# A change to a kernel

A Trainium2 kernel in raw Bass. Each change is traced through the code before it is run; then its result is given, and at the end why.

## The inputs

The reference program's inputs, by name, type and shape:

~~~text
L0_attn_x: float32 [4, 1024, 128]
L0_attn_Wz0: float32 [128, 128]
L0_attn_bz0: float32 [128]
L0_attn_Wh0: float32 [128, 128]
L0_attn_bh0: float32 [128]
L0_attn_Wz1: float32 [128, 128]
L0_attn_bz1: float32 [128]
L0_attn_Wh1: float32 [128, 128]
L0_attn_bh1: float32 [128]
L0_ffn_slot_init: float32 [64, 128]
L0_ffn_w1: float32 [256, 64]
L0_ffn_b1: float32 [64]
L0_ffn_w2: float32 [64, 64]
L0_ffn_b2: float32 [64]
L0_ffn_tau: float32 [1]
L0_ffn_Wih: float32 [384, 128]
L0_ffn_Whh: float32 [384, 128]
L0_ffn_bih: float32 [384]
L0_ffn_bhh: float32 [384]
L0_ffn_wq: float32 [128, 32]
L0_ffn_bq: float32 [32]
L0_ffn_wk: float32 [128, 32]
L0_ffn_bk: float32 [32]
L0_ffn_wv: float32 [128, 128]
L0_ffn_bv: float32 [128]
L0_ffn_ln_g: float32 [128]
L0_ffn_ln_b: float32 [128]
L0_ffn_wvp: float32 [128, 128]
L0_ffn_bvp: float32 [128]
L0_ffn_wo: float32 [128, 128]
L0_ffn_bo: float32 [128]
L1_attn_Wq: float32 [128, 128]
L1_attn_bq: float32 [128]
L1_attn_Wk: float32 [128, 128]
L1_attn_bk: float32 [128]
L1_attn_Wv: float32 [128, 128]
L1_attn_bv: float32 [128]
L1_attn_Wo: float32 [128, 128]
L1_attn_bo: float32 [128]
L1_attn_sample_idx: int32 [35]
L1_ffn_gate_w: float32 [2, 128]
L1_ffn_w1: float32 [2, 128, 512]
L1_ffn_b1: float32 [2, 512]
L1_ffn_w2: float32 [2, 512, 128]
L1_ffn_b2: float32 [2, 128]
L1_ffn_sw1: float32 [128, 512]
L1_ffn_sb1: float32 [512]
L1_ffn_sw2: float32 [512, 128]
L1_ffn_sb2: float32 [128]
L2_attn_Wq: float32 [128, 1024]
L2_attn_bq: float32 [1024]
L2_attn_Wk: float32 [128, 1024]
L2_attn_bk: float32 [1024]
L2_attn_Wv: float32 [128, 1024]
L2_attn_bv: float32 [1024]
L2_attn_Wo: float32 [1024, 128]
L2_attn_bo: float32 [128]
L2_ffn_router_w: float32 [8, 128]
L2_ffn_w13: float32 [8, 128, 512]
L2_ffn_w2: float32 [8, 256, 128]
L3_attn_norm_w: float32 [128]
L3_attn_skip_w: float32 [256, 128]
L3_attn_in_w: float32 [256, 128]
L3_attn_conv_w: float32 [256, 1, 4]
L3_attn_conv_b: float32 [256]
L3_attn_wd1: float32 [64, 256]
L3_attn_wd2: float32 [256, 64]
L3_attn_wd2_b: float32 [256]
L3_attn_wb: float32 [16, 256]
L3_attn_wc: float32 [16, 256]
L3_attn_A_log: float32 [256, 16]
L3_attn_W_D: float32 [256]
L3_attn_out_w: float32 [128, 256]
L3_ffn_Wr: float32 [128, 8]
L3_ffn_br: float32 [8]
L3_ffn_W1: float32 [8, 128, 512]
L3_ffn_b1: float32 [8, 512]
L3_ffn_W2: float32 [8, 512, 128]
L3_ffn_b2: float32 [8, 128]
~~~

## The kernel

This version passes the check below. Parts that the changes do not touch are left out, as marked.

~~~python
import numpy as np
import concourse.bass as bass
from concourse import mybir
from contextlib import ExitStack
F32 = mybir.dt.float32
FR = mybir.dt.float32r
I32 = mybir.dt.int32
ALU = mybir.AluOpType
ACT = mybir.ActivationFunctionType
AX = mybir.AxisListType.X
FILL = -3.0e38
NB, L, D = 4, 1024, 128
T = NB * L
NT = T // 128
CH = 512
NCH = T // CH
GROUPS = [
# ... lines 18 to 38 left out
LAST = 8
def place():
    off, at, spans = 0, {}, []
# ... lines 42 to 65 left out
class Sig:
    def __init__(self, lent, keys):
        self.sem, first = lent
        self.keys, self.n = list(keys), 0
        self.place = {k: first + j + 1 for j, k in enumerate(self.keys)}
        assert len(self.place) == len(self.keys), "an event twice"
        lent[1] += len(self.keys)
    def __call__(self, key):
        assert self.keys[self.n] == key, (self.keys[self.n], key)
        self.n += 1
        return self.sem, 1
    def at(self, key):
        return self.sem, self.place[key]
# ... lines 79 to 81 left out
    def wait_ge(self, sem, n):
        if n > self.passed.get(id(sem), 0):
            self.eng.wait_ge(sem, n)
            self.passed[id(sem)] = n
class Arena:
    def __init__(self, mem, memr, size, at=0):
        self.mem, self.memr, self.size, self.o = mem, memr, size, at
    def __call__(self, cols, rows=128, dt=F32):
        assert self.o + cols <= self.size, ("arena", self.o + cols, self.size)
        v = (self.memr if dt == FR else self.mem)[0:rows, self.o:self.o + cols]
        self.o += cols
        return v.bitcast(dt) if dt == I32 else v
def g3(ap, n):
    return ap.rearrange("p (n k) -> p n k", n=n)
def spread(ap, k):
    return ap.unsqueeze(2).to_broadcast([ap.shape[0], ap.shape[1], k])
def ch(ap, i, k=CH):
    return ap[:, i * k:(i + 1) * k]
def tile(ap, i):
    return ap[:, i * 128:(i + 1) * 128]
# ... lines 102 to 108 left out
def build(nc, wp, xT_d, sidx_d, cs_d, vecs_d, out_d):
    at, spans, WN = place()
    ctx = ExitStack()
    lone = lambda n: ctx.enter_context(nc.semaphore(n))
    sem = Semaphores(lone)
    s_w = [lone(f"s_w{i}") for i in range(len(GROUPS))]
# ... lines 115 to 120 left out
    rows_d = nc.dram_tensor("rows", (NCH, 32, CH), F32).ap()
    base = (nc.sbuf_base + 63) // 64 * 64
    SMN = 512
    TN = (nc.sbuf_usable_end - base) // 4 - WN - 2 * T - SMN - 64
    mem = {}
    for name, n in (("W", WN), ("XT", T), ("XK", T), ("SM", SMN), ("TMP", TN)):
        mem[name] = nc.alloc_sbuf_tensor_at(name, [128, n], F32, offset=base)
# ... lines 128 to 130 left out
    W = mem["W"]
    XT, XK, SM = mem["XT"][:, :], mem["XK"][:, :], mem["SM"][:, :]
    PSALL = nc.alloc_psum_tensor("ps", [128, 4096], F32)[:, :]
    PS = [PSALL[:, i * 512:(i + 1) * 512] for i in range(8)]
    def w(name):
        r, o, c = at[name]
        return W[0:r, o:o + c]
    arena = lambda: Arena(mem["TMP"], mem["TMPr"], TN)
    arena_xk = lambda: Arena(mem["XK"], mem["XKr"], T)
# ... lines 140 to 146 left out
    turn = lambda out, x, ident: nc.tensor.transpose(out, x, ident)
# ... lines 148 to 151 left out
    acopy = lambda o, a: nc.scalar.copy(o, a)
    copy = lambda o, a: nc.vector.tensor_copy(o, a)
    tt = lambda o, a, b, op: nc.vector.tensor_tensor(o, a, b, op)
# ... lines 155 to 157 left out
    gtt = lambda o, a, b, op: nc.gpsimd.tensor_tensor(o, a, b, op)
    minus = lambda o, a, h: tt(o, a, h.bitcast(F32), ALU.subtract)
# ... lines 160 to 173 left out
        def pool(e):
            nc.gpsimd.drain().then_inc(s_fence, 1)
            e.wait_ge(s_fence, 4 * n)
        return dict(pe=pe, dve=dve, act=scalar, pool=pool, n=n)
    XP = 4096 + 256
    xh_all, xl_all = mem["TMPr"][:, XP:XP + T], mem["TMPr"][:, XP + T:XP + 2 * T]
    LN_SRC = lambda k: XK if k == 5 else XT
    LN_ROUTE = {5: ("rwT", 3)}
    LN_ALONE = [k for k in (1, 2, 3, 4, 5, 8) if k <= LAST]
    ln_plans = {}
    for k in LN_ALONE:
        p = ln_plans[k] = [("centre", (k, 0)), ("centre", (k, 1))]
        for i in range(NCH):
            if i + 2 < NCH:
                p.append(("centre", (k, i + 2)))
            p.append(("norm", (k, i)))
# ... lines 190 to 193 left out
            if k in LN_ROUTE and i > 1:
                p.append(("route", (k, i - 2)))
        if k < 8:
            p.append(("back", (k, 7)))
        if k in LN_ROUTE:
            p += [("route", (k, 6)), ("route", (k, 7))]
    ln_all = [x for k in LN_ALONE for x in ln_plans[k]]
    ln_cen = Sig(sem("ln_centred"), of(ln_all, "centre"))
    ln_sq = Sig(sem("ln_squares"), of(ln_all, "norm"))
    ln_sd = Sig(sem("ln_deviation"), of(ln_all, "norm"))
    ln_rs = Sig(sem("ln_reciprocal"), of(ln_all, "norm"))
    ln_xk = Sig(sem("ln_normed"), of(ln_all, "norm"))
# ... lines 206 to 210 left out
    ln_lg = Sig(sem("ln_logits"), of(ln_all, "route"))
    def layernorm(k):
        ar = arena()
        junk = [ar(512) for _ in range(2)]
        ss, rs, sd = SM[:, 0:32], SM[:, 32:64], SM[:, 480:512]
        src, plan = LN_SRC(k), ln_plans[k]
        last, routed = k == 8 or k == LAST, k in LN_ROUTE
        if last:
            plan = [(s, a) for s, a in plan if s in ("centre", "norm")]
        pc, pt = PS[0:4], PS[4:7]
        q4 = lambda ap, i: ap[:, 4 * i:4 * i + 4]
        def pe(e):
            for step, (_, i) in plan:
# ... lines 224 to 229 left out
                elif step == "back":
# ... lines 231 to 233 left out
                    for j in range(4):
                        r = turn(tile(pt[i % 3], j), tile(XK, 4 * i + j), w("ident"))
                    r.then_inc(*ln_tr((k, i)))
                elif step == "route":
                    name, g = LN_ROUTE[k]
                    e.wait_ge(*ln_xa.at((k, i)))
                    e.wait_ge(s_w[g], 16)
                    for c in range(4 * i, 4 * i + 4):
                        r = mm(PS[7][:, c * 8:c * 8 + 8], tile(XT, c), w(name))
# ... lines 243 to 248 stand in the diff
                    for j in range(4):
                        c = 4 * i + j
# ... lines 251 to 254 left out
                elif step == "back" and routed:
                    e.wait_ge(*ln_tr.at((k, i)))
                    acopy(ch(XT, i), pt[i % 3]).then_inc(*ln_xa((k, i)))
        def dve(e):
            for step, (_, i) in plan:
                if step == "norm":
# ... lines 261 to 263 left out
                    tt(g3(ch(XK, i), 4), g3(pc[i % 4], 4), spread(q4(rs, i), 128), ALU.mult).then_inc(*ln_xk((k, i)))
                elif step == "back" and routed:
                    x, h, l = ch(XT, i), ch(xh_all, i), ch(xl_all, i)
                    e.wait_ge(*ln_xa.at((k, i)))
                    copy(h, x).then_inc(*ln_xh((k, i)))
                    e.wait_ge(*ln_xh.at((k, i)))
                    minus(l, x, h).then_inc(*ln_xl((k, i)))
                elif step == "back":
                    e.wait_ge(*ln_tr.at((k, i)))
                    copy(ch(XT, i), pt[i % 3]).then_inc(*ln_xv((k, i)))
        def sync(e):
            if last:
                for i in range(NCH):
# ... lines 277 to 283 stand in the diff
        Ba, Bz, Bs, Bg, Bh = ([ar(512) for _ in range(3)] for _ in range(5))
        nb, bh5 = SM[:, 64:66], SM[:, 66:68]
# ... lines 286 to 298 left out
        before = lambda p, n: seq[p - n]
        def pe(e):
            e.wait_ge(s_w[0], 16)
            for p, (l, i) in enumerate(seq):
# ... lines 303 to 306 left out
                if p >= 4:
                    e.wait_ge(*sg.at(before(p, 4)))
                    e.wait_ge(*gg.at(before(p, 4)))
# ... lines 310 to 312 left out
        def scalar(e):
            e.wait_ge(s_w[0], 16)
            e.wait_ge(*bias.at("bh5"))
            for p, (l, i) in enumerate(seq):
                pz, ph = PS[2 * (p % 4)], PS[2 * (p % 4) + 1]
                e.wait_ge(*zh.at((l, i)))
                if p >= 3:
                    e.wait_ge(*hs.at(before(p, 3)))
# ... lines 321 to 323 left out
        def dve(e):
            nc.vector.memset(eps, 1e-5).then_inc(s_eps, 1)
            nc.vector.memset(power, -0.5).then_inc(s_eps, 1)
            e.wait_ge(s_w[0], 16)
# ... lines 328 to 330 left out
            for p, (l, i) in enumerate(seq):
                a, z, s, g = Ba[p % 3], Bz[p % 3], Bs[p % 3], Bg[p % 3]
                e.wait_ge(*sg.at((l, i)))
                if p >= 3:
                    e.wait_ge(*hs.at(before(p, 3)))
# ... lines 336 to 341 left out
                if l == 0:
                    h = ch(H1, i)
                    first = H1[:, i * 512 - 1:i * 512] if i % 2 else 0.5
                else:
                    h = Bh[i % 3]
                    first = Bh[(i - 1) % 3][:, 511:512] if i % 2 else 0.5
# ... lines 348 to 350 left out
        def pool(e):
            for i in range(NCH):
                e.wait_ge(*hs.at((1, i)))
                gtt(ch(XT, i), ch(XT, i), Bh[i % 3], ALU.add).then_inc(*added(i))
        return dict(pe=pe, dve=dve, act=scalar, pool=pool)
    def stage2():
        ar = arena()
# ... lines 358 to 375 left out
        ident = w("ident")
# ... lines 377 to 388 left out
        top, sub, ex, rep, neq, kept = (Sig(sem("s2_" + n), range(NCH)) for n in ("top8", "shifted", "exp", "replaced", "taken", "kept"))
# ... lines 390 to 515 left out
        def dve(e):
# ... lines 517 to 583 left out
            s3, p3 = g3(sc, 4), g3(PS[2][0:64, 0:256], 4)
# ... lines 585 to 612 left out
        def pool(e):
            for i in range(NCH):
                e.wait_ge(*ex.at(i))
                e.wait_ge(*neq.at(i))
                gtt(c4(E, i), c4(E, i), c4(R, i), ALU.mult).then_inc(*kept(i))
        return dict(pe=pe, dve=dve, act=scalar, pool=pool)
    def stage3():
        ar = arena()
        NU = 560
        hm, hmT, ident, ones = w("hm"), w("hmT"), w("ident"), w("ones")
# ... lines 623 to 634 left out
        ar.o = mark
# ... lines 636 to 702 left out
        plan_b1, plan_b2, plan = [], [], []
        kv0 = keys_values(0)
        for _ in range(4):
# ... lines 706 to 764 left out
        def bank_free(e, s, a):
            before = bank3[s, a][1]
# ... lines 767 to 851 left out
        def unit_pe(e, step, u):
            b, j = divmod(u, 5)
            if step == "score":
# ... lines 855 to 858 left out
                kh, kl = KTs[b % 2]
# ... lines 860 to 960 left out
        def side_dve(e, step, a):
# ... lines 962 to 974 left out
            elif step == "hot":
# ... lines 976 to 978 left out
                k, before = hot_of[step, a]
# ... lines 980 to 996 left out
            elif step == "uhot":
                b, i, j = a
                k, before = hot_of[step, a]
# ... lines 1000 to 1107 left out
        def pool(e):
            nc.gpsimd.dma_start(sidx, sidx_d.partition_broadcast(128)).then_inc(s_idx, 16)
            for step, a in plan_b1 + plan_b2:
                side_pool(e, step, a)
            fence_a["pool"](e)
            for step, a in plan:
                side_pool(e, step, a)
        fence_a = fence()
        return dict(pe=pe, dve=dve, act=scalar, pool=pool)
    def stage4():
        ar, ax = arena(), arena_xk()
# ... lines 1119 to 1131 left out
        plan, second, pend = [("x", 0), ("choose", 0)], [], []
# ... lines 1133 to 1158 left out
        high, low = Sig(sem("s4_high"), order), Sig(sem("s4_low"), order)
# ... lines 1160 to 1252 left out
        def pool(e):
            for step, a in plan:
                if step == "choose":
                    xl, (h0x, l0x, h1x, l1x) = xb[a % 2][1], mb[a % 2]
                    e.wait_ge(*ch_mask.at(a))
                    e.wait_ge(*x_low.at(a))
                    if a >= 2:
                        e.wait_ge(*up_pe.at((a - 2, 7)))
                    gtt(l1x, xl.bitcast(F32), mask, ALU.mult).then_inc(*l1(a))
                    e.wait_ge(*l1.at(a))
                    gtt(l0x, xl.bitcast(F32), l1x.bitcast(F32), ALU.subtract).then_inc(*l0(a))
        return dict(pe=pe, dve=dve, act=scalar, pool=pool)
    def stage5():
        ar = arena()
# ... lines 1267 to 1275 left out
        co, ident = w("coss"), w("ident")
# ... lines 1277 to 1307 left out
        plan = [("weights", 0), ("x", (0, 0)), ("x", (0, 1))]
# ... lines 1309 to 1346 left out
        st = of(plan, "state")
# ... lines 1348 to 1356 left out
        def bank_free(e, s, a):
            before = bank2[s, a][1]
# ... lines 1359 to 1452 left out
        def scalar(e):
            e.wait_ge(s_w[3], 16)
            for step, a in plan:
# ... lines 1456 to 1461 left out
                elif step == "query" and a[1] < 2:
# ... lines 1463 to 1467 left out
                    for r in (0, 64):
                        last = act(q[r:r + 64, :], p[r0:r0 + 64, :], ACT.Relu, bias=bb[r0:r0 + 64, :])
# ... lines 1470 to 1477 left out
                elif step == "state":
                    k, before = sbuf_of[a]
# ... lines 1480 to 1489 left out
        def dve(e):
# ... lines 1491 to 1494 left out
            for step, a in plan:
# ... lines 1496 to 1512 left out
                elif step == "query" and a[1] > 1:
# ... lines 1514 to 1518 left out
                    for r in (0, 64):
                        last = ts(q[r:r + 64, :], p[r0:r0 + 64, :], bb[r0:r0 + 64, :], 0.0, ALU.add, ALU.max)
                    last.then_inc(*q_dve(a))
                elif step == "value":
# ... lines 1523 to 1527 left out
                    tt(v5(sets[m % 2][4])[:, c, :, 0:64], g3(bank(step, a)[:, 256:512], 4), g3(bvr[:, o:o + 256], 4), ALU.add).then_inc(*v_dve(a))
# ... lines 1529 to 1533 left out
                elif step == "out":
# ... lines 1535 to 1543 left out
                    tt(g3(ch(Ok, c, 256), 4), o4[:, :, 0:64], spread(dn, 64), ALU.mult).then_inc(*o_out(a))
                elif step == "oturn":
                    m, h = a
                    e.wait_ge(*t_act.at(a))
                    minus(ch(OT[1], h), PS[7], ch(OT[0], h)).then_inc(*t_dve(a))
# ... lines 1549 to 1557 left out
                elif step == "wo":
# ... lines 1559 to 1561 left out
                    copy(Wo[0], x).then_inc(*wo_dve((a, "high")))
                    e.wait_ge(*wo_dve.at((a, "high")))
                    minus(Wo[1], x, Wo[0]).then_inc(*wo_dve((a, "low")))
        def pool(e):
            e.wait_ge(s_cs, 16)
            for step, a in plan:
                if step == "query":
                    m, h = a
                    i = its[m][2]
                    Qr, Qe = sets[m % 2][0:2]
                    e.wait_ge(*(q_act if h < 2 else q_dve).at(a))
                    set_free(e, m)
                    gtt(ch(Qe, h), ch(Qr, h), ch(CS, i), ALU.mult).then_inc(*q_pool(a))
        def sync(e):
            e.wait_ge(s_fence, 4 * begun)
            nc.sync.dma_start(CS, cs_d).then_inc(s_cs, 16)
            nc.sync.dma_start(bvr, vecs_d[1:2, :].partition_broadcast(128)).then_inc(s_bv, 16)
        begun = fences[0]
# ... lines 1580 to 1592 stand in the diff
        def down(a):
            _, e, i, c = a
            if c == (nd - 1 if e == 0 else 0):
                plan.append(("gate", (k, e, i)))
            plan.append(("down", a))
        for e in range(8):
            for i in range(NCH):
                for c in range(nd):
                    a = (k, e, i, c)
                    plan.append(("up", a))
                    second.append(a)
                    if len(second) > 1:
# ... lines 1605 to 1614 stand in the diff
                            plan.append(("split", (k, i + 2)))
                    if len(pend) > ahead - 1:
                        down(pend.pop(0))
                    if e == 1 and i == 0 and c == 0:
                        plan.append(("row", (k, NCH - 1)))
                if i == 1 and e + 1 < 8:
                    plan.append(("weights", (k, e + 1)))
# ... lines 1622 to 1626 left out
    moe_plans = {k: moe_plan(k) for k in MOE if k <= LAST}
    moe_all = [x for k in moe_plans for x in moe_plans[k]]
    moe_on = [k for k in MOE if k <= LAST]
# ... lines 1630 to 1642 stand in the diff
    mo_up = Sig(sem("moe_up"), mo_ups)
    mo_up2 = Sig(sem("moe_up_second"), [a for a in mo_ups if a[0] == 6])
    mo_silu = Sig(sem("moe_silu"), [a for a in mo_ups if a[0] == 6])
# ... lines 1646 to 1651 left out
    mo_nb = Sig(sem("moe_bias_negated"), ("nb",))
    mo_down = Sig(sem("moe_down"), of(moe_all, "down"))
    gates = of(moe_all, "gate")
# ... lines 1655 to 1671 stand in the diff
            pairs = [(PS[1], PS[2]), (PS[3], PS[4]), (PS[5], PS[6])]
            po, rb, rt = [PS[7]], None, ax
        else:
# ... lines 1675 to 1682 stand in the diff
            kh, kl = wb[x % 2]
            e.wait_ge(s_w[g], 16)
            if x >= 2:
                e.wait_ge(*mo_down.at((k, x - 2, NCH - 1, nd - 1)))
            u, d = up_w[:, x * nu * 128:(x + 1) * nu * 128], dn_w[:, x * nd * 128:(x + 1) * nd * 128]
            copy(kh[:, 0:nu * 128], u)
            copy(kh[:, nu * 128:], d).then_inc(*me_w((k, x, "high")))
            e.wait_ge(*me_w.at((k, x, "high")))
            minus(kl[:, 0:nu * 128], u, kh[:, 0:nu * 128])
            minus(kl[:, nu * 128:], d, kh[:, nu * 128:]).then_inc(*me_w((k, x, "low")))
        def front(e):
            at_ = lambda name: mr_dve.at((k, name))
            sig = lambda name: mr_dve((k, name))
            nc.vector.memset(pr, FILL)
            if k == 6:
                nc.vector.memset(rp, FILL).then_inc(*sig("fill"))
                e.wait_ge(*ln_lg.at((5, 7)))
                copy(LG, PS[7][:, 0:256]).then_inc(*sig("logits"))
            else:
                nc.vector.memset(g3(msk, 8)[:, :, 1:8], 1.0)
                nc.vector.memset(g3(msk, 8)[:, :, 0:1], 0.0).then_inc(*sig("fill"))
                tt(l3, l3, w("brr").unsqueeze(1).to_broadcast([128, NT, 8]), ALU.add).then_inc(*sig("logits"))
            e.wait_ge(*at_("logits"))
# ... lines 1706 to 1711 stand in the diff
            nc.vector.reciprocal(s, s).then_inc(*sig("reciprocal"))
            e.wait_ge(*at_("reciprocal"))
            e.wait_ge(*at_("fill"))
            tt(p3, l3, spread(s, 8), ALU.mult).then_inc(*sig("probs"))
# ... lines 1716 to 1722 stand in the diff
                    e.wait_ge(*mr_dve.at((k, b - 1, BATCH[k][2].split()[-1])))
                for c in range(8):
                    last = nc.vector.max(V8[:, c * 8:c * 8 + 8], pb[:, c, :])
                last.then_inc(*sig("top"))
                e.wait_ge(*at_("top"))
                if k == 6:
                    stt(sb2, v3[:, :, 0], 1e-6, v3[:, :, 1], ALU.add, ALU.add).then_inc(*sig("pair"))
                    e.wait_ge(*at_("pair"))
                    nc.vector.reciprocal(sb2, sb2).then_inc(*sig("pair_reciprocal"))
                    copy(g3(rp, 8)[:, :, 0:2], v3[:, :, 0:2]).then_inc(*sig("first"))
                else:
                    nc.vector.tensor_tensor_scan(cum, msk, V8, 0.0, ALU.mult, ALU.add).then_inc(*sig("cum"))
                    e.wait_ge(*at_("cum"))
                    ts(cum, cum, 0.8, None, ALU.is_lt).then_inc(*sig("below"))
                    e.wait_ge(*at_("below"))
                    nc.vector.memset(c3[:, :, 0:1], 1.0).then_inc(*sig("always"))
                    e.wait_ge(*at_("always"))
                    tt(rp, V8, cum, ALU.mult).then_inc(*sig("kept_probs"))
            elif r == 1:
                if k == 6:
                    e.wait_ge(*at_("first"))
                else:
                    e.wait_ge(*at_("kept_probs"))
                    ts(cum, cum, -FILL, FILL, ALU.mult, ALU.add).then_inc(*sig("fill"))
                    e.wait_ge(*at_("fill"))
                    tt(rp, rp, cum, ALU.add).then_inc(*sig("kept_or_fill"))
                    e.wait_ge(*at_("kept_or_fill"))
                for c in range(8):
                    last = nc.vector.match_replace(R[:, c * 16:c * 16 + 16], rp[:, c * 8:c * 8 + 8],
                                                   pr[:, (8 * b + c) * 16:(8 * b + c) * 16 + 16], FILL)
                last.then_inc(*sig("replaced"))
            else:
                e.wait_ge(*at_("replaced"))
                tt(wk, r3, pb, ALU.not_equal).then_inc(*sig("taken"))
                e.wait_ge(*at_("taken"))
                tt(wk, wk, pb, ALU.mult).then_inc(*sig("kept"))
# ... lines 1759 to 1764 stand in the diff
        plan = moe_plans[k]
        order, gorder = of(plan, "up"), of(plan, "gate")
        nth, gth = {a: j for j, a in enumerate(order)}, {a: j for j, a in enumerate(gorder)}
# ... lines 1768 to 1771 left out
        bank0 = turns([(s, a) for s, a in plan if s in ("gate", "row")], 1)
        low = lambda a: (mo_lpool if k == 6 and odd(a) else mo_ldve).at(a)
        nB1 = SM[:, 340:372]
        unit = lambda a: slice(4 * a[1] + a[3], 4 * a[1] + a[3] + 1)
# ... lines 1776 to 1782 stand in the diff
                    i = a[1]
# ... lines 1784 to 1803 stand in the diff
                            e.wait_ge(*mo_prod.at(back(a, 3)))
                        pg, pu = pairs[nth[a] % 3]
                        mm3(pg, (tile(wh, c), tile(wl, c)), xs).then_inc(*mo_up(a))
                        mm3(pu, (tile(wh, 2 + c), tile(wl, 2 + c)), xs).then_inc(*mo_up2(a))
                    else:
                        if nth[a] >= 5:
                            e.wait_ge(*low(back(a, 5)))
                        mm3(ups[nth[a] % 5], (tile(wh, c), tile(wl, c)), xs).then_inc(*mo_up(a))
                elif step == "down":
                    _, x, i, c = a
                    wh, wl = wb[x % 2]
                    q = gth[k, x, i]
                    e.wait_ge(*low(a))
                    if k == 6:
                        e.wait_ge(*mr_dve.at((k, "logits")))
                    if c == 0 and q >= len(po):
                        e.wait_ge(*mg_out.at(gback((k, x, i), len(po))))
                    mm3(po[q % len(po)], (tile(wh, nu + c), tile(wl, nu + c)), hb[nth[a] % NH], c == 0, c == nd - 1).then_inc(*mo_down(a))
        def scalar(e):
            for step, a in plan:
                if step == "split":
                    acopy(ch(xh_all, a[1]), ch(XT, a[1])).then_inc(*m8_xh(a[1]))
                elif step == "front":
                    e.wait_ge(*mr_dve.at((k, "shifted")))
# ... lines 1828 to 1835 stand in the diff
                        e.wait_ge(*mg_out.at(gback(a, 2)))
                    acopy(gb[gth[a] % 2], PS[0]).then_inc(*mg_act(a))
# ... lines 1838 to 1847 left out
                elif step == "parts" and k == 6:
# ... lines 1849 to 1851 left out
                    acopy(hb[nth[a] % NH][0], fb[nth[a] % 3]).then_inc(*mo_high(a))
                elif step == "parts" and a[3] < 3:
                    e.wait_ge(*mo_high.at(a))
                    e.wait_ge(*mo_nb.at("nb"))
                    if nth[a] >= 4:
                        e.wait_ge(*low(back(a, 4)))
                    act(rb[nth[a] % 4], hb[nth[a] % NH][0].bitcast(F32), ACT.Identity, bias=nB1[:, unit(a)]).then_inc(*mo_qact(a))
# ... lines 1859 to 1865 stand in the diff
            for step, a in plan:
                if step == "front":
# ... lines 1868 to 1877 stand in the diff
                    if nth[a] >= 3:
                        e.wait_ge(*low(back(a, 3)))
                    tt(fb[nth[a] % 3], pairs[nth[a] % 3][1], sb[nth[a] % 2], ALU.mult).then_inc(*mo_prod(a))
                elif step == "parts" and k == 8:
                    if a[3] == 3:
                        e.wait_ge(*mo_high.at(a))
                        if nth[a] >= 4:
                            e.wait_ge(*low(back(a, 4)))
# ... lines 1886 to 1889 left out
                    stt(hb[nth[a] % NH][1], ups[nth[a] % 5], nB1[:, unit(a)], rb[nth[a] % 4], ALU.max, ALU.subtract).then_inc(*mo_ldve(a))
                elif step == "parts" and not odd(a):
                    h, l = hb[nth[a] % NH]
                    e.wait_ge(*mo_high.at(a))
                    minus(l, fb[nth[a] % 3], h).then_inc(*mo_ldve(a))
                elif step == "down" and a[3] == nd - 1:
# ... lines 1896 to 1899 left out
                    e.wait_ge(*mg_act.at(g))
# ... lines 1901 to 1904 left out
                    else:
                        stt(v, o, B2[:, x:x + 1], gt, ALU.add, ALU.mult).then_inc(*mg_out(g))
# ... lines 1907 to 1921 stand in the diff
                    gtt(l, fb[nth[a] % 3], h.bitcast(F32), ALU.subtract).then_inc(*mo_lpool(a))
                elif step == "down" and a[3] == nd - 1:
                    _, x, i, c = a
                    g, y = (k, x, i), ch(XT, i)
                    e.wait_ge(*mg_out.at(g))
                    if x:
                        e.wait_ge(*mg_add.at((k, x - 1, i)))
                    gtt(y, y, vb[gth[g] % 2], ALU.add).then_inc(*mg_add(g))
        return dict(pe=pe, dve=dve, act=scalar, pool=pool)
    def stage6():
        return moe_stage(6)
    Wtap = w("w13")[:, 0:1024]
    def scan_stage():
# ... lines 1935 to 1941 stand in the diff
        Bb, Ub, Hb, Cb = ([ar(512) for _ in range(n)] for n in (4, 6, 4, 4))
        Cr = [ar(512) for _ in range(2)]
        pC, pn, Ab, Yp, pr = PS[1], PS[2], (PS[0], PS[3], PS[4]), PS[5:7], PS[7]
        skT, cb = w("skT"), SM[:, 328:330]
        Bw = [ar(512, 32), ar(512, 32)]
        BCs = [ar(512, 64, FR), ar(512, 64, FR)]
        s2 = ar(32, 64, FR)
# ... lines 1949 to 1954 left out
        def prepare(i):
            yield [("open", (i, 0))]
            yield [("gate", (i, 0)), ("conv", (i, 0))]
            yield [("conv_out", (i, 0))]
            yield [("shut", (i, 0)), ("open", (i, 1))]
            yield [("gate", (i, 1)), ("conv", (i, 1))]
# ... lines 1961 to 1968 left out
        NORM = {6: ("centre", "square", "root", "norm", "back", "rows", "back2", "rows2"),
                7: ("centre", "square", "root", "norm", "back", "rows", "logits")}
# ... lines 1971 to 1977 stand in the diff
        nxt = None
        for g in range(-2, GN + 1):
# ... lines 1980 to 1995 left out
            if nxt is not None and g % 16 != 0:
                plan += next(nxt, [])
            i, j = divmod(g, 16)
            if 1 <= i < NCH and 2 <= j < 9:
                plan.append(norm(7, i - 1)[j - 2])
            if g >= 0 and i + 2 < NCH and j >= 9:
                plan += norm(6, i + 2)[j - 9:j - 8] if j < 15 else norm(6, i + 2)[6:8]
        plan.append(("result", NCH - 1))
        plan += norm(7, NCH - 1)
# ... lines 2005 to 2020 left out
        read = lambda g, x: (hc_pool if by_pool(g) else hc_dve).at((g, x))
        c_act = Sig(sem("s7_carried"), [(g, e) for g, e in GE if g // 16 % 2 == 0])
        n_cen, n_sq, n_x = (Sig(sem("s7_norm_" + n), of(plan, p)) for n, p in (("centred", "centre"), ("squares", "square"), ("normed", "norm")))
        n_va, n_rt, n_tr = (Sig(sem("s7_norm_" + n), of(plan, p)) for n, p in (("variance", "root"), ("root", "root"), ("turned", "back")))
        n_xa, n_tr2, n_xk = (Sig(sem("s7_norm_" + n), of(plan, p)) for n, p in (("rows", "rows"), ("turned2", "back2"), ("rows2", "rows2")))
# ... lines 2026 to 2035 left out
        before = turns(takers, 1)
        let_go = {"skip": gt_dve, "conv": ev_act, "rank": rk_dve, "bc": bc_dve, "delta": ab_act, "output": res_dve}
        bank = lambda s, a: pr
        def bank_free(e, s, a):
            last = before[s, a][1]
# ... lines 2041 to 2045 left out
        def pe(e):
            e.wait_ge(s_w[5], 16)
            for step, a in plan:
                if step == "centre":
                    n, i = a
                    last = norm_let_go[a]
# ... lines 2052 to 2063 left out
                        r = turn(tile(pn, j), tile(x, j), w("ident"))
# ... lines 2065 to 2077 left out
                        r = turn(tile(pn, j), tile(x, j), w("ident"))
# ... lines 2079 to 2112 left out
                elif step == "read" and not by_pool(a):
# ... lines 2114 to 2119 left out
                    mm(pC, s2[:, 16 + n:17 + n].to_broadcast([64, 128]), BC).then_inc(*c_pe(a))
                elif step == "tail":
                    i, n = divmod(a, 16)
                    for x in range(2):
# ... lines 2124 to 2126 left out
                        mm(Yp[x], w("ident"), Cb[(2 * a + x) % 4], n == 0, n == 15).then_inc(*y_pe((a, x)))
# ... lines 2128 to 2133 left out
        def carry(e, g, x):
            if g >= 0 and g // 16 % 2 == 0:
                j = x * 16 + g % 16
                e.wait_ge(*h_dve.at((g, x)))
                acopy(car[:, j:j + 1], Hb[(2 * g + x) % 4][:, 511:512]).then_inc(*c_act((g, x)))
        def scalar(e):
            e.wait_ge(s_w[5], 16)
            act(negA, w("Alog"), ACT.Exp).then_inc(*s_aexp("A"))
            e.wait_ge(*const.at("A"))
            for step, a in plan:
# ... lines 2144 to 2151 left out
                elif step == "norm":
# ... lines 2153 to 2160 left out
                elif step == "rows":
                    e.wait_ge(*n_tr.at(a))
                    acopy(ch(XT, a[1]), pn).then_inc(*n_xa(a))
                elif step == "logits":
# ... lines 2165 to 2170 stand in the diff
                elif step == "open":
                    i, x = a
                    sk = ch(sets[i % 2][0], x)
# ... lines 2174 to 2176 left out
                elif step == "conv_out":
# ... lines 2178 to 2180 left out
                    act(ch(sets[i % 2][1], x), pr, ACT.Tanh, scale=0.5, bias=cb[:, x:x + 1]).then_inc(*xt_act(a))
                    if i:
                        e.wait_ge(*dl_dve.at(i - 1))
                    act(ch(ev, x), pr, ACT.Identity, scale=0.5, bias=cb[:, x:x + 1]).then_inc(*ev_act(a))
# ... lines 2185 to 2194 left out
                elif step == "bc_out":
# ... lines 2196 to 2198 left out
                    acopy(Bw[a % 2], bank("bc", a)[0:32, :]).then_inc(*raw_act(a))
# ... lines 2200 to 2209 left out
        def dve(e):
            ts(cb, w("convb"), 0.5, None, ALU.mult).then_inc(*const("bias"))
            copy(s2, w("ss2")).then_inc(*const("select"))
# ... lines 2213 to 2215 left out
            tt(g3(Wtap, 4), g3(Wtap, 4), w("inT").unsqueeze(1).to_broadcast([128, 4, 256]), ALU.mult).then_inc(*taps("taps"))
            for step, a in plan:
                if step == "gate":
# ... lines 2219 to 2227 left out
                elif step == "rank_out":
# ... lines 2229 to 2231 left out
                    copy(d1, bank("rank", a)[0:64, :]).then_inc(*rk_dve(a))
                elif step == "bc_out":
# ... lines 2234 to 2236 left out
                    copy(BC[0:32, :], p[0:32, :]).then_inc(*bh_dve(a))
                    e.wait_ge(*bh_dve.at(a))
                    e.wait_ge(*raw_act.at(a))
                    minus(BC[32:64, :], p[0:32, :], BC[0:32, :]).then_inc(*bc_dve(a))
# ... lines 2241 to 2250 left out
                elif step == "body":
                    i, n = divmod(a, 16)
                    for x in range(2):
                        q, j = 2 * a + x, x * 16 + n
                        first = 0.0 if i % 2 == 0 else car[:, j:j + 1]
# ... lines 2256 to 2263 left out
                        nc.vector.tensor_tensor_scan(Hb[q % 4], Ab[q % 3], Ub[q % 6], first, ALU.mult, ALU.add).then_inc(*h_dve((a, x)))
# ... lines 2265 to 2286 left out
        def pool(e):
            e.wait_ge(s_eps, 2)
            for step, a in plan:
                if step == "root":
                    n, i = a
                    r = root(i) if n == 6 else root(i)[:, 0:4]
                    e.wait_ge(*n_sq.at(a))
                    if n == 6:
                        nc.gpsimd.tensor_scalar(r[:, 4:8], q4(ss, i), 1 + 1e-5, 1e-10, ALU.mult, ALU.add)
# ... lines 2296 to 2301 stand in the diff
                    gtt(dx, dl, xs, ALU.mult).then_inc(*dx_pool(a))
                elif step == "head":
                    i, n = divmod(a, 16)
                    dx = sets[i % 2][3]
                    e.wait_ge(s_row_in[a % 4], 16 * (a // 4 + 1))
                    e.wait_ge(*dx_pool.at(i))
                    for x in range(2):
                        q = 2 * a + x
                        if q >= 6:
                            e.wait_ge(*h_dve.at(GE[q - 6]))
                        gtt(Ub[q % 6], ch(dx, x), Bb[a % 4], ALU.mult).then_inc(*u_pool((a, x)))
                elif step == "body" and by_pool(a):
                    k = pool_turn[a]
                    e.wait_ge(s_row_c[k % 2], 16 * (k // 2 + 1))
                    for x in range(2):
                        q = 2 * a + x
                        e.wait_ge(*h_dve.at((a, x)))
                        if a >= 2:
                            e.wait_ge(*y_pe.at((a - 2, x)))
                        gtt(Cb[q % 4], Cr[k % 2], Hb[q % 4], ALU.mult).then_inc(*hc_pool((a, x)))
        def sync(e):
            e.wait_ge(*me_w.at((6, 7, "low")))
# ... lines 2324 to 2339 left out
        return dict(pe=pe, dve=dve, act=scalar, pool=pool, sync=sync)
# ... lines 2341 to 2348 left out
    weights = lambda g: nc.sync.dma_start(W[:, spans[g][0]:spans[g][1]], wp[:, src[g]:src[g] + spans[g][1] - spans[g][0]])
    def late_weights(n):
        def sync(e):
            e.wait_ge(s_fence, 4 * n)
            for g in (1, 2, 3):
                e.wait_ge(s_w[g], 16)
            weights(LATE).then_inc(s_w[LATE], 16)
# ... lines 2356 to 2359 left out
    for k in range(1, LAST + 1):
        s = stages[k - 1]()
        for part in (s if isinstance(s, list) else [s]):
# ... lines 2363 to 2372 left out
        for part in parts:
# ... lines 2374 to 2378 left out
        for part in parts:
# ... lines 2380 to 2384 left out
        for part in parts:
# ... lines 2386 to 2390 left out
        for part in parts:
# ... lines 2392 to 2401 left out
        for part in parts:
# ... lines 2403 to 2505 left out
~~~

## The check

Each version is built for the chip and then run in the instruction-level simulator with its race detector on. The run must end, and the outputs must be finite and agree with the reference within bounds. A version can fail by a data race, a semaphore race, a deadlock, NaN or inf, wrong values, a read of memory that it has not written, or a refusal by the build. The simulator fills memory that was never written with NaN and refuses most reads of bytes that still belong to an earlier tile.

## Change 1, to the kernel above

~~~diff
--- before.py
+++ after.py
@@ -243,6 +243,8 @@
                     r.then_inc(*ln_lg((k, i)))
         def scalar(e):
             e.wait_ge(s_eps, 1)
+            if k == 5:
+                first_weights_high(e, 6)
             for step, (_, i) in plan:
                 if step == "norm":
                     e.wait_ge(*ln_cen.at((k, i)))
@@ -277,7 +279,10 @@
                     e.wait_ge(*ln_xk.at((k, i)))
                     nc.sync.dma_start(out_d.rearrange("b (n p) d -> p (b n) d", p=128)[:, 4 * i:4 * i + 4, :],
                                       g3(ch(XK, i), 4)).then_inc(s_out, 16)
-        return dict(pe=pe, dve=dve, act=scalar, sync=sync)
+        def pool(e):
+            if k == 5:
+                first_weights_low(e, 6)
+        return dict(pe=pe, dve=dve, act=scalar, pool=pool, sync=sync)
     def stage1():
         ar = arena()
         H1 = ar(T)
@@ -1580,13 +1585,15 @@
         return dict(pe=pe, dve=dve, act=scalar, pool=pool, sync=sync)
     MOE = {6: dict(nu=4, nd=2, ahead=3, g=4), 8: dict(nu=4, nd=4, ahead=4, g=6)}
     FRONT = "logits max shifted sum reciprocal probs".split()
-    BATCH = {6: ("top pair pair_reciprocal first", "replaced", "taken kept scaled"),
-             8: ("top cum below always kept_probs", "fill kept_or_fill replaced", "taken kept")}
+    BATCH = {6: ("top pair pair_reciprocal first", "replaced", "taken kept scaled high low"),
+             8: ("top cum below always kept_probs", "fill kept_or_fill replaced", "taken kept high low")}
     LG = mem["TMP"][:, TN - 256:TN]
+    first_w = {6: (768, w("w13")[:, 0:512], w("w2e")[:, 0:256]), 8: (1024, w("W1")[:, 0:512], w("W2")[:, 0:512])}
+    first_wb = {k: [mem["TMPr"][:, TN - 256 - j * n:TN - 256 - (j - 1) * n] for j in (2, 1)] for k, (n, u, d) in first_w.items()}
     def moe_plan(k):
         nd, ahead = MOE[k]["nd"], MOE[k]["ahead"]
         plan, second, pend = [], [], []
-        part = {6: (0, 1, 1), 8: (0, 1, 2)}[k]
+        part, start = {6: (0, 1, 1), 8: (0, 1, 2)}[k], {6: (2, 2, 2), 8: (2, 3, 4)}[k]
         if k == 8:
             plan += [("split", (k, 0)), ("split", (k, 1))]
         plan.append(("front", k))
@@ -1605,10 +1612,13 @@
                         pend.append(second.pop(0))
                         plan.append(("parts", pend[-1]))
                     if e == 0:
-                        b = 0 if i == 0 else (i + 1) // 2 if i % 2 else None
-                        if b is not None and b < 4:
-                            plan += [("route", (k, b, r)) for r in range(3) if part[r] == c]
-                        j = i * nd + c - (nd + 1)
+                        u = i * nd + c
+                        if u == 1:
+                            plan.append(("probs", k))
+                        plan += [("route", (k, 0, r)) for r in range(3) if start[r] == u]
+                        if i and i % 2 == 0:
+                            plan += [("route", (k, i // 2, r)) for r in range(3) if part[r] == c]
+                        j = u - (nd + 1)
                         if j >= 0 and j % nd == 0:
                             plan.append(("row", (k, j // nd)))
                         if k == 8 and c == 1 and i + 2 < NCH:
@@ -1630,13 +1640,16 @@
     mr_keys = []
     for st, a in moe_all:
         if st == "front":
-            mr_keys += [(a, "fill")] + [(a, n) for n in FRONT]
+            mr_keys += [(a, n) for n in ["fill"] + FRONT[:3]]
+        elif st == "probs":
+            mr_keys += [(a, n) for n in FRONT[3:]]
         elif st == "route":
             mr_keys += [(a[0], a[1], n) for n in BATCH[a[0]][a[2]].split()]
     mr_dve = Sig(sem("moe_route"), mr_keys)
     mr_act = Sig(sem("moe_route_exp"), moe_on)
     mr_zero = Sig(sem("moe_rows_zeroed"), moe_on)
-    me_w = Sig(sem("moe_weights"), [(k, e, s) for k in moe_on for e in range(8) for s in ("high", "low")])
+    me_w = Sig(sem("moe_weights"), [(k, e, s) for k in moe_on for e in range(1, 8) for s in ("high", "low")])
+    mf_high, mf_low = (Sig(sem("moe_first_weights_" + n), moe_on) for n in ("high", "low"))
     me_sel = Sig(sem("moe_select"), moe_on)
     odd = lambda a: a[3] % 2 == 1
     mo_ups = of(moe_all, "up")
@@ -1655,17 +1668,29 @@
     mg_pe, mg_act = (Sig(sem("moe_gate_" + n), gates) for n in ("pe", "act"))
     mg_out, mg_add = (Sig(sem("moe_" + n), gates) for n in ("gated", "added"))
     rows = of(moe_all, "row")
-    mw_pe, mw_act, mw_dve = (Sig(sem("moe_row_" + n), rows) for n in ("pe", "high", "low"))
+    mw_pe, mw_act = (Sig(sem("moe_row_" + n), rows) for n in ("pe", "act"))
     m8_xh, m8_xl = Sig(sem("moe_x_high"), range(NCH)), Sig(sem("moe_x_low"), range(NCH))
     sem.keep()
+    def first_weights_high(e, k):
+        n, u, d = first_w[k]
+        kh = first_wb[k][0]
+        e.wait_ge(s_w[MOE[k]["g"]], 16)
+        acopy(kh[:, 0:512], u)
+        acopy(kh[:, 512:], d).then_inc(*mf_high(k))
+    def first_weights_low(e, k):
+        n, u, d = first_w[k]
+        kh, kl = first_wb[k]
+        e.wait_ge(*mf_high.at(k))
+        gtt(kl[:, 0:512], u, kh[:, 0:512].bitcast(F32), ALU.subtract)
+        gtt(kl[:, 512:], d, kh[:, 512:].bitcast(F32), ALU.subtract).then_inc(*mf_low(k))
     def moe_stage(k):
         nu, nd, ahead, g = (MOE[k][n] for n in ("nu", "nd", "ahead", "g"))
         nw = nu + nd
-        ar, ax = Arena(mem["TMP"], mem["TMPr"], TN - 256), arena_xk()
-        WT, WK = ar(T, 40, FR), ar(256)
-        assert ar.o == XP
+        ar, ax = Arena(mem["TMP"], mem["TMPr"], TN - 256 - 2 * first_w[k][0]), arena_xk()
+        WT, WK = ar(T, 40, FR), ar(64)
+        ar.o = XP
         ar.o += 2 * T
-        wb = [(ar(nw * 128, dt=FR), ar(nw * 128, dt=FR)) for _ in range(2)]
+        wb = [first_wb[k], (ar(nw * 128, dt=FR), ar(nw * 128, dt=FR))]
         s8 = ar(8, 40, FR)
         if k == 6:
             sb, fb = [ar(512) for _ in range(2)], [ar(512) for _ in range(3)]
@@ -1675,8 +1700,10 @@
             rb, rt = [ax(512) for _ in range(4)], ar
             ups, po = PS[1:6], PS[6:8]
         pr, V8, R, rp, cum, msk = rt(NT * 16), rt(64), rt(128), rt(64), rt(64), rt(64)
+        WKR = [rt(320, dt=FR) for _ in range(2)]
+        WKF = [x.bitcast(F32) for x in WKR]
         m, s, s2 = SM[:, 96:128], SM[:, 128:160], SM[:, 160:192]
-        l3, p3, w3 = g3(LG, NT), g3(pr, NT)[:, :, 0:8], g3(WK, NT)
+        l3, p3, wk = g3(LG, NT), g3(pr, NT)[:, :, 0:8], g3(WK, 8)
         v3, r3, c3 = g3(V8, 8), g3(R, 8)[:, :, 0:8], g3(cum, 8)
         up_w, dn_w = (w(n) for n in (("w13", "w2e") if k == 6 else ("W1", "W2")))
         def weights(e, x):
@@ -1706,6 +1733,9 @@
             nc.vector.tensor_reduce(m, l3, AX, ALU.max).then_inc(*sig("max"))
             e.wait_ge(*at_("max"))
             tt(l3, l3, spread(m, 8), ALU.subtract).then_inc(*sig("shifted"))
+        def probs(e):
+            at_ = lambda name: mr_dve.at((k, name))
+            sig = lambda name: mr_dve((k, name))
             e.wait_ge(*mr_act.at(k))
             nc.vector.tensor_reduce(s, l3, AX, ALU.add).then_inc(*sig("sum"))
             e.wait_ge(*at_("sum"))
@@ -1716,7 +1746,7 @@
         def route(e, b, r):
             at_ = lambda name: mr_dve.at((k, b, name))
             sig = lambda name: mr_dve((k, b, name))
-            wk, pb, sb2 = w3[:, 8 * b:8 * b + 8, :], p3[:, 8 * b:8 * b + 8, :], s2[:, 8 * b:8 * b + 8]
+            pb, sb2 = p3[:, 8 * b:8 * b + 8, :], s2[:, 8 * b:8 * b + 8]
             if r == 0:
                 e.wait_ge(*mr_dve.at((k, "probs")))
                 if b:
@@ -1759,6 +1789,14 @@
                 if k == 6:
                     e.wait_ge(*at_("kept"))
                     tt(wk, wk, spread(sb2, 8), ALU.mult).then_inc(*sig("scaled"))
+                high, low = g3(WKR[b % 2], 8)[:, :, 0:8], g3(WKR[b % 2], 8)[:, :, 32:40]
+                e.wait_ge(*at_("scaled" if k == 6 else "kept"))
+                e.wait_ge(*mr_zero.at(k))
+                if b >= 2:
+                    e.wait_ge(*mw_pe.at((k, 2 * b - 3)))
+                copy(high, wk).then_inc(*sig("high"))
+                e.wait_ge(*at_("high"))
+                tt(low, wk, g3(WKF[b % 2], 8)[:, :, 0:8], ALU.subtract).then_inc(*sig("low"))
         hb = [(ar(512, dt=FR), ar(512, dt=FR)) for _ in range(ahead + 2)]
         gb = [ax(512) for _ in range(2)]
         vb = [ax(512) for _ in range(2)]
@@ -1776,7 +1814,7 @@
         def bank0_free(e, s, a):
             before = bank0[s, a][1]
             if before is not None:
-                e.wait_ge(*(mg_act if before[0] == "gate" else mw_dve).at(before[1]))
+                e.wait_ge(*(mg_act if before[0] == "gate" else mw_act).at(before[1]))
         def pe(e):
             for step, a in plan:
                 if step == "row":
@@ -1784,20 +1822,20 @@
                     bank0_free(e, step, a)
                     e.wait_ge(*mr_dve.at((k, i // 2, BATCH[k][2].split()[-1])))
                     for j in range(4):
-                        c = 4 * i + j
-                        r = turn(tile(PS[0][0:8, :], j), WK[:, c * 8:c * 8 + 8], w("ident"))
+                        c = 4 * (i % 2) + j
+                        r = turn(tile(PS[0][0:40, :], j), WKF[i // 2 % 2][:, c * 40:c * 40 + 40], w("ident"))
                     r.then_inc(*mw_pe(a))
                 elif step == "gate":
                     _, x, i = a
                     bank0_free(e, step, a)
-                    e.wait_ge(*mw_dve.at((k, i)))
+                    e.wait_ge(*mw_act.at((k, i)))
                     e.wait_ge(*me_sel.at(k))
                     mm(PS[0], s8[:, x:x + 1].to_broadcast([40, 128]), ch(WT, i)[0:40, :]).then_inc(*mg_pe(a))
                 elif step == "up":
                     _, x, i, c = a
                     wh, wl = wb[x % 2]
                     xs = (ch(xh_all, i), ch(xl_all, i))
-                    e.wait_ge(*me_w.at((k, x, "low")))
+                    e.wait_ge(*(me_w.at((k, x, "low")) if x else mf_low.at(k)))
                     e.wait_ge(*(ln_xl.at((5, i)) if k == 6 else m8_xl.at(i)))
                     if k == 6:
                         if nth[a] >= 3:
@@ -1828,8 +1866,7 @@
                     act(LG, LG, ACT.Exp).then_inc(*mr_act(k))
                 elif step == "row":
                     e.wait_ge(*mw_pe.at(a))
-                    e.wait_ge(*mr_zero.at(k))
-                    acopy(ch(WT, a[1])[0:8, :], PS[0][0:8, :]).then_inc(*mw_act(a))
+                    acopy(ch(WT, a[1])[0:40, :], PS[0][0:40, :]).then_inc(*mw_act(a))
                 elif step == "gate":
                     e.wait_ge(*mg_pe.at(a))
                     if gth[a] >= 2:
@@ -1859,7 +1896,6 @@
         def dve(e):
             e.wait_ge(s_w[7], 16)
             copy(s8, w("sel16r")).then_inc(*me_sel(k))
-            weights(e, 0)
             if k == 8:
                 ts(nB1, B1, -1.0, None, ALU.mult).then_inc(*mo_nb("nb"))
                 e.wait_ge(*mo_nb.at("nb"))
@@ -1868,10 +1904,8 @@
                     front(e)
                 elif step == "route":
                     route(e, a[1], a[2])
-                elif step == "row":
-                    x = ch(WT, a[1])
-                    e.wait_ge(*mw_act.at(a))
-                    minus(x[32:40, :], PS[0][0:8, :], x[0:8, :]).then_inc(*mw_dve(a))
+                elif step == "probs":
+                    probs(e)
                 elif step == "up" and k == 6:
                     e.wait_ge(*mo_silu.at(a))
                     e.wait_ge(*mo_up2.at(a))
@@ -1907,15 +1941,14 @@
                 elif step == "weights":
                     weights(e, a[1])
         def pool(e):
-            if k == 6:
-                nc.gpsimd.memset(WT.bitcast(F32), 0.0).then_inc(*mr_zero(k))
+            for x in WKF:
+                last = nc.gpsimd.memset(x, 0.0)
+            last.then_inc(*mr_zero(k))
             for step, a in plan:
                 if step == "split":
                     i = a[1]
                     e.wait_ge(*m8_xh.at(i))
                     gtt(ch(xl_all, i), ch(XT, i), ch(xh_all, i).bitcast(F32), ALU.subtract).then_inc(*m8_xl(i))
-                    if i == 1:
-                        nc.gpsimd.memset(WT.bitcast(F32), 0.0).then_inc(*mr_zero(k))
                 elif step == "parts" and k == 6 and odd(a):
                     h, l = hb[nth[a] % NH]
                     e.wait_ge(*mo_high.at(a))
@@ -1935,7 +1968,7 @@
         negA, car, ss = SM[:, 244:276], SM[:, 276:308], SM[:, 0:32]
         root = lambda i: SM[:, 372 + 8 * i:380 + 8 * i]
         q4 = lambda ap, i: ap[:, 4 * i:4 * i + 4]
-        ar = Arena(mem["TMP"], mem["TMPr"], TN - 256)
+        ar = Arena(mem["TMP"], mem["TMPr"], TN - 256 - 2 * first_w[8][0])
         sets = [tuple(ar(1024) for _ in range(4)) for _ in range(2)]
         ev = ar(1024)
         d1 = ar(512, 64)
@@ -1971,7 +2004,7 @@
         norm = lambda n, i: [(s, (n, i)) for s in NORM[n]]
         turning = {i: ((i + 1) % NCH, (i + 2) % NCH) for i in range(NCH)}
         turning[6], turning[7] = (7, 2), (5, 3)
-        plan = norm(6, 0)
+        plan = norm(6, 0) + [("weights", 8)]
         for j, y in enumerate(prepare(0)):
             plan += y
             plan += norm(6, 1)[j:j + 1]
@@ -2165,6 +2198,8 @@
                     i = a[1]
                     e.wait_ge(*n_lg.at(a))
                     acopy(LG[:, 32 * i:32 * i + 32], pn[:, 0:32]).then_inc(*n_lgs(a))
+                elif step == "weights":
+                    first_weights_high(e, 8)
                 elif step == "rows2":
                     e.wait_ge(*n_tr2.at(a))
                     act(ch(XK, a[1]), pn, ACT.Copy, scale=w("normw")).then_inc(*n_xk(a))
@@ -2296,6 +2331,8 @@
                     nc.gpsimd.tensor_scalar(r[:, 0:4], q4(ss, i), 1e-5, None, ALU.add).then_inc(*n_va(a))
                     e.wait_ge(*n_va.at(a))
                     gtt(r, r, power if n == 6 else power[:, 0:4], ALU.pow).then_inc(*n_rt(a))
+                elif step == "weights":
+                    first_weights_low(e, 8)
                 elif step == "dx":
                     sk, xs, dl, dx = sets[a % 2]
                     e.wait_ge(*dl_dve.at(a))
~~~

### Trace

1. Hunks in order.
 - `layernorm`: ACT calls `first_weights_high(e, 6)` and a new `pool` calls `first_weights_low(e, 6)`, both when `k == 5`.
 - `BATCH` gains `high low`. `first_w` names the first expert's weights and `first_wb` a TMP range ending at TN-256. `start` is added.
 - The plan places `("probs", k)` at u == 1 and `route` 0 at `start`. Later batches go to even i.
 - Keys: `mr_keys` is split, `me_w` starts at expert 1, `mf_high`/`mf_low` are new, and `mw_dve` is gone.
 - Arena: WK shrinks to 64 columns, `wb[0]` becomes `first_wb[k]`, and two WKR of 320 columns appear.
 - `front` is split into `front` and `probs`. `route` writes high and low parts. The row transpose is 40 wide and ACT copies 40 rows.
 - Pool zeroes WKR, no longer WT. `scan_stage` has a smaller arena and a `("weights", 8)` step on ACT and Pool.

2. First-weight ranges. For k=6, n=768: j=2 gives [TN-1792, TN-1024) and j=1 gives [TN-1024, TN-256). For k=8, n=1024: [TN-2304, TN-1280) and [TN-1280, TN-256). LG starts at TN-256, so they only touch. The moe arena limit `TN - 256 - 2 * first_w[k][0]` equals the lower edge. Widths: 512+256 = 6·128 for k=6, and 512+512 = 8·128 for k=8. Expert 0 of `up_w` is columns 0 to 512, and of `dn_w` 0 to nd·128, which match `first_w`.

3. Who writes `wb[0]` before the first `up`? ACT writes kh in two copies, the second incrementing `mf_high`. Pool waits on it, writes both parts of kl, and increments `mf_low`. PE waits `mf_low.at(k)` when x is 0. The increments sit on the last instruction of an in-order engine. Pool reads only ACT's kh and the loaded W, not a Pool result, so the Q7 cores' lack of a barrier does not bite. Expert 2 overwrites `wb[0]` after `mo_down.at((k, 0, 7, nd-1))`, the last reader of expert 0.

4. Is `me_w` still consistent? Keys are experts 1 to 7. `weights(e, 0)` is removed and the plan emits `("weights", (k, e + 1))` for e = 0 to 6, so calls 1 to 7 match. The scan's `me_w.at((6, 7, "low"))` still names an existing key. `mf_high` and `mf_low` are called for 6 then 8, the order of `moe_on`.

5. Could layernorm 5 hang on `e.wait_ge(s_w[MOE[k]["g"]], 16)`, that is s_w[4]? This needs group 4's load issued before any fence that follows layernorm 5. `late_weights(n)` is printed, but LATE and the attachment point are left out. Likewise the scan's ACT waits for s_w[6] right after `norm(6, 0)`. The printed head of its `sync` waits only for the end of stage 6's weight splitting, which fits an early load, but the rest is left out. No printed line forms a cycle. This remains a residual risk.

6. Stage order. Does zeroing WKR in XK (k=6, `rt` is ax, columns 896 to 1536) race with layernorm 5 using XK? The old first Pool instruction of stage 6 zeroed WT at TMP columns 0 to 4096. That overlaps layernorm's `junk` at 0 to 1024, so that passing access needed Pool to be ordered behind layernorm 5. The stage joins are left out. With that ordering, XK is also free. Adding a Pool part to layernorm only puts work before that point. Nothing printed contradicts it.

7. `mr_keys` against emission. Front emits fill, logits, max, shifted; `["fill"] + FRONT[:3]` agrees. Probs emits sum, reciprocal, probs; `FRONT[3:]` agrees. Route r=2 emits taken, kept, (scaled), high, low, which agrees for both k. ACT's exp waits for `shifted`, and DVE's `probs` waits for `mr_act`. ACT reaches front before any up, so DVE at u=1 waits on nothing later than itself.

8. Trips with nd=2. Rows come at u = 3+2j: row 0 at 3, row 1 at 5, row 2 at 7, row 3 at 9, row 4 at 11, row 6 at 15, row 7 at expert 1.
 - Route 0 is at u=2, before row 0. Route 1 is at 4 and 5, before row 2 at 7. Route 2 is at 8 and 9, before row 4. Route 3 is at 12 and 13, before row 6.
 - With nd=4: rows at 5, 9, 13, 17, 21, 25, 29. Route 0 is at 2, 3, 4; route 1 at 8, 8+1, 8+2; route 2 at 16 to 18; route 3 at 24 to 26. Rows 2, 4 and 6 at 13, 21 and 29 follow.

9. WKR reuse. Batch 2 writes WKR[0], last read by row 1, and waits `mw_pe.at((k, 1))`. Batch 3 waits for row 3. Those rows are at u=5 and 9 against routes at 9 and 13 (nd=2), or 9 and 17 against 18 and 26. The waited rows always come first, so there is no deadlock. Pool's zeroing is waited for through `mr_zero` before `high`. PE waits for `low`, and so inherits it.

10. Does one shared WK of 64 columns lose data? Batch b's `low` is its last reader. The next batch's r=0 waits for (b-1, "low"), since the last name of `BATCH[k][2]` is now `low`.

11. Values and shapes. Each 40-column group holds high at 0:8, zeros at 8:32 and low at 32:40. For row i, c = 4(i%2)+j picks 0 to 7, and `c*40+40` reaches 320. Transposed, [128,40] gives [40,128] at PS[0][0:40]. ACT then writes all 40 rows of WT, so the removed WT memset leaves no NaN. High is already rounded, and low is wk minus high rounded, the same pair as before. The Trainium skill's PSUM page says only TensorE, ScalarE and VectorE reach PSUM; Pool's new operands are all SBUF.

12. Bank 0. `mw_dve` is replaced by `mw_act` in both `bank0_free` and the gate. DVE no longer reads PS[0] in a row, so ACT's copy is the only reader. The gate also reads WT, which that same copy completed.

13. Space. k=6 in XK: 896+640+1024+1024 = 3584 of 4096. In TMP, k=8 grows by 640 columns net, and the scan limit falls by 2048. WN and some allocations are left out, so the total cannot be formed.

14. Weighing. Printed keys, counts and orders all close. The riskiest new access is expert 0's `wb[0]` read by PE, closed by `mf_low.at(k)`. What remains is unseen: when groups 4 and 6 are loaded (a hang), and the arena totals (a refusal). The forecast is that the version passes.

Verdict before the run: it passes the check (chance of passing: 77 in 100).

### Result

The version passed the check.

## Why change 1 passed

A near version read memory that it had not written, or went out of bounds:

~~~text
RuntimeError: Attempt to read data for sbuf tensor XK_52 (id: 9) accessed memory that's potentially conflicting with
  - XKr_53 (line 129, 
~~~

From that version to this one:

~~~diff
--- before.py
+++ after.py
@@ -1701,7 +1701,6 @@
             ups, po = PS[1:6], PS[6:8]
         pr, V8, R, rp, cum, msk = rt(NT * 16), rt(64), rt(128), rt(64), rt(64), rt(64)
-        wko = rt.o
         WKR = [rt(320, dt=FR) for _ in range(2)]
-        WKF = [rt.mem[:, wko + 320 * j:wko + 320 * j + 320] for j in range(2)]
+        WKF = [x.bitcast(F32) for x in WKR]
         m, s, s2 = SM[:, 96:128], SM[:, 128:160], SM[:, 160:192]
         l3, p3, wk = g3(LG, NT), g3(pr, NT)[:, :, 0:8], g3(WK, 8)
~~~

The easy place to break was the pair of names for the new row buffers. `rt(320, dt=FR)` takes its view from `memr`, so for k=6, where `rt` is `ax`, WKR lies in XKr. DVE writes `copy(high, wk)` through WKR. The F32 view WKF is then read by DVE in `tt(low, wk, g3(WKF[b % 2], 8)[:, :, 0:8], ALU.subtract)` and by PE in `turn(...)`, and Pool's `memset(x, 0.0)` writes through it.

`WKF = [x.bitcast(F32) for x in WKR]` keeps that view on the tensor that holds the writes. The near version sliced `rt.mem` from `wko`: the same columns, but under the F32 tensor XK. Its message reports a read of `XK_52` as potentially conflicting with `XKr_53`. The refused read is likely DVE's `low` of batch 0, the first read of WKF after a write through WKR; the message is cut off and names no instruction.

The rule comes from the check and the message: the simulator refuses most reads of bytes that belong to another tensor, even at the same address. The order itself is kept by `mr_zero`, by `at_("high")`, by the wait of PE on the last name of `BATCH[k][2]`, and by `mw_pe.at((k, 2 * b - 3))` before reuse. Both versions address the same columns, so the fault seems to be the checker's only; a chip was not run.

The trace in hindsight. Steps 8 to 11 carried the forecast, closing order, reuse and contents of the row buffers. The recounts hold: XK use is 896+640+1024+1024 = 3584, and rows 1 and 3 stand at u = 5 and 9, or 9 and 17, before the routes that wait for them.

The gap is that no step asked under which tensor name WKF reads what WKR wrote, the point on which the near version failed; step 14 ranked `wb[0]` as riskiest instead. Steps 5, 6 and 13 rested on left-out lines. Step 6's ordering of Pool behind all readers of XK was inferred from a TMP access. The pass settles for this check that s_w[4] and s_w[6] arrive, that this stage join suffices, and that the arenas fit.

To carry over. When a change adds a second-dtype view of a buffer in memory held by two overlapping tensors, check that each read goes through the tensor that was written, as a `bitcast` of the same view does, and not merely through the same columns.
